# Tensor engine's entry into the expert loop: the wait on the row-scatter semaphore and the warm-up matmuls after it

A Trainium2 kernel in raw Bass, reviewed for correctness before it was run.

## The reference

~~~python
import numpy as np
import jax
import jax.numpy as jnp
def _softmax(x, axis=-1):
    return jax.nn.softmax(x, axis=axis)
def _gelu(x):
    return jax.nn.gelu(x, approximate=True)
def _silu(x):
    return jax.nn.silu(x)
def _sigmoid(x):
    return jax.nn.sigmoid(x)
def _layernorm(x, axis=-1, eps=1e-05):
    m = jnp.mean(x, axis=axis, keepdims=True)
    v = jnp.var(x, axis=axis, keepdims=True)
    return (x - m) / jnp.sqrt(v + eps)
def _scatter_add(tgt, idx, src, axis=0):
    return tgt.at[idx].add(src)
def _segment_sum(src, seg, n):
    return jax.ops.segment_sum(src, seg, n)
kernel_name = 'mk_perceiver_d1_seqx_r8_d2a0ea'
def setup_inputs(seed: int=0):
    np.random.seed(seed)
    _w = jnp.asarray
    def _rec_inputs():
        import jax
        import jax.numpy as jnp
        _rk = jax.random.key(seed)
        x = -0.0003929 + 0.9999 * jax.random.normal(jax.random.fold_in(_rk, 1), (128, 32, 128), jnp.float32)
        _lenS = 32 - jax.random.randint(jax.random.fold_in(_rk, 7), (128,), 0, max(1, 32 // 4) + 1, jnp.int32)
        _lenS2 = 257 - jax.random.randint(jax.random.fold_in(_rk, 8), (128,), 0, max(1, 257 // 4) + 1, jnp.int32)
        _ctx_768P = jax.random.normal(jax.random.fold_in(_rk, 11), (128, 16, 96), jnp.float32)
        _ctx_768c = jax.random.dirichlet(jax.random.fold_in(_rk, 511), 0.3 * jnp.ones((16,), jnp.float32), (128, 257))
        _ctx_768t = jnp.einsum('bsk,bkd->bsd', _ctx_768c, _ctx_768P)
        _ctx_768t = _ctx_768t * jax.lax.rsqrt(jnp.mean(jnp.square(_ctx_768t)) + 1e-12) * 0.953939
        ctx_768 = -0.00055796 + 0.999787 * (_ctx_768t + 0.3 * jax.random.normal(jax.random.fold_in(_rk, 611), (128, 257, 96), jnp.float32))
        return (x, ctx_768)
    x, ctx_768 = _rec_inputs()
    def _L0_xattn_setup():
        import jax, jax.numpy as jnp
        import numpy as np
        HEADS = 16
        DIM_HEAD = 64
        SCALE = DIM_HEAD ** (-0.5)
        key = jax.random.key(seed)
        ks = jax.random.split(key, 6)
        B, N, C = (4, 512, 128)
        M, Cc = (64, 96)
        inner = HEADS * DIM_HEAD
        s = lambda d: d ** (-0.5)
        return {'x': jax.random.normal(ks[0], (B, N, C), jnp.float32), 'context': jax.random.normal(ks[1], (B, M, Cc), jnp.float32), 'Wq': jax.random.normal(ks[2], (C, inner), jnp.float32) * s(C), 'Wk': jax.random.normal(ks[3], (Cc, inner), jnp.float32) * s(Cc), 'Wv': jax.random.normal(ks[4], (Cc, inner), jnp.float32) * s(Cc), 'Wo': jax.random.normal(ks[5], (inner, C), jnp.float32) * s(inner), 'bo': jnp.zeros((C,), jnp.float32)}
    _L0_xattn_all = _L0_xattn_setup()
    _L0_xattn_in = {k: v for k, v in _L0_xattn_all.items() if k in ('Wq', 'Wk', 'Wv', 'Wo', 'bo')}
    del _L0_xattn_all
    def _L0_attn_setup():
        import jax, jax.numpy as jnp
        import numpy as np
        B, T, C, H = (4, 256, 128, 16)
        D = C // H
        def _wkv_parallel(k, v, exp_w, exp_u):
            Tn = k.shape[1]
            exp_k = jnp.exp(k)
            exp_ek_v = exp_k * v
            t_idx = jnp.arange(Tn, dtype=k.dtype)
            log_alpha = jnp.log(exp_w)
            alpha_pow = jnp.exp(t_idx[None, :, None, None] * log_alpha)
            alpha_next_pow = alpha_pow * exp_w
            f_a = exp_ek_v / alpha_next_pow
            f_b = exp_k.sum(-1, keepdims=True) / alpha_next_pow
            cs_a = jnp.cumsum(f_a, axis=1)
            cs_b = jnp.cumsum(f_b, axis=1)
            zero_a = jnp.zeros_like(cs_a[:, :1])
            zero_b = jnp.zeros_like(cs_b[:, :1])
            excl_a = jnp.concatenate([zero_a, cs_a[:, :-1]], axis=1)
            excl_b = jnp.concatenate([zero_b, cs_b[:, :-1]], axis=1)
            state_a = jnp.nan_to_num(alpha_pow * excl_a, nan=0.0, posinf=0.0)
            state_b = jnp.nan_to_num(alpha_pow * excl_b, nan=0.0, posinf=0.0)
            exp_u_k = exp_u * exp_k
            num = state_a + exp_u_k * v
            den = jnp.maximum(state_b + exp_u_k.sum(-1, keepdims=True), 1e-06)
            return num / den
        key = jax.random.key(seed)
        ks = jax.random.split(key, 10)
        s = 1.0 / np.sqrt(C)
        return {'x': jax.random.normal(ks[0], (B, T, C), jnp.float32), 'mix_k': jax.random.uniform(ks[1], (1, 1, C), jnp.float32), 'mix_v': jax.random.uniform(ks[2], (1, 1, C), jnp.float32), 'mix_r': jax.random.uniform(ks[3], (1, 1, C), jnp.float32), 'W_key': jax.random.normal(ks[4], (C, C), jnp.float32) * s, 'W_value': jax.random.normal(ks[5], (C, C), jnp.float32) * s, 'W_receptance': jax.random.normal(ks[6], (C, C), jnp.float32) * s, 'W_output': jax.random.normal(ks[7], (C, C), jnp.float32) * s, 'time_decay': jax.random.normal(ks[8], (H,), jnp.float32) - 5.0, 'time_first': jax.random.normal(ks[9], (H,), jnp.float32)}
    _L0_attn_all = _L0_attn_setup()
    _L0_attn_in = {k: v for k, v in _L0_attn_all.items() if k in ('mix_k', 'mix_v', 'mix_r', 'W_key', 'W_value', 'W_receptance', 'W_output', 'time_decay', 'time_first')}
    del _L0_attn_all
    def _L0_ffn_setup():
        import jax, jax.numpy as jnp
        import numpy as np
        D_MODEL, D_FF, N_EXP = (128, 512, 8)
        key = jax.random.key(seed)
        ks = jax.random.split(key, 8)
        s = lambda fan_in: 1.0 / np.sqrt(fan_in)
        x = jax.random.normal(ks[0], (4, 256, D_MODEL), dtype=jnp.float32)
        Wr = jax.random.uniform(ks[1], (N_EXP, D_MODEL), jnp.float32, -s(D_MODEL), s(D_MODEL))
        br = jax.random.uniform(ks[2], (N_EXP,), jnp.float32, -s(D_MODEL), s(D_MODEL))
        W1 = jax.random.uniform(ks[3], (N_EXP, D_FF, D_MODEL), jnp.float32, -s(D_MODEL), s(D_MODEL))
        b1 = jax.random.uniform(ks[4], (N_EXP, D_FF), jnp.float32, -s(D_MODEL), s(D_MODEL))
        W2 = jax.random.uniform(ks[5], (N_EXP, D_MODEL, D_FF), jnp.float32, -s(D_FF), s(D_FF))
        b2 = jax.random.uniform(ks[6], (N_EXP, D_MODEL), jnp.float32, -s(D_FF), s(D_FF))
        return {'x': x, 'Wr': Wr, 'br': br, 'W1': W1, 'b1': b1, 'W2': W2, 'b2': b2}
    _L0_ffn_all = _L0_ffn_setup()
    _L0_ffn_in = {k: v for k, v in _L0_ffn_all.items() if k in ('Wr', 'br', 'W1', 'b1', 'W2', 'b2')}
    del _L0_ffn_all
    return {'x': x, 'ctx_768': ctx_768, 'L0_xattn_Wq': _L0_xattn_in['Wq'], 'L0_xattn_Wk': _L0_xattn_in['Wk'], 'L0_xattn_Wv': _L0_xattn_in['Wv'], 'L0_xattn_Wo': _L0_xattn_in['Wo'], 'L0_xattn_bo': _L0_xattn_in['bo'], 'L0_attn_mix_k': _L0_attn_in['mix_k'], 'L0_attn_mix_v': _L0_attn_in['mix_v'], 'L0_attn_mix_r': _L0_attn_in['mix_r'], 'L0_attn_W_key': _L0_attn_in['W_key'], 'L0_attn_W_value': _L0_attn_in['W_value'], 'L0_attn_W_receptance': _L0_attn_in['W_receptance'], 'L0_attn_W_output': _L0_attn_in['W_output'], 'L0_attn_time_decay': _L0_attn_in['time_decay'], 'L0_attn_time_first': _L0_attn_in['time_first'], 'L0_ffn_Wr': _L0_ffn_in['Wr'], 'L0_ffn_br': _L0_ffn_in['br'], 'L0_ffn_W1': _L0_ffn_in['W1'], 'L0_ffn_b1': _L0_ffn_in['b1'], 'L0_ffn_W2': _L0_ffn_in['W2'], 'L0_ffn_b2': _L0_ffn_in['b2']}
def reference(x, ctx_768, L0_xattn_Wq, L0_xattn_Wk, L0_xattn_Wv, L0_xattn_Wo, L0_xattn_bo, L0_attn_mix_k, L0_attn_mix_v, L0_attn_mix_r, L0_attn_W_key, L0_attn_W_value, L0_attn_W_receptance, L0_attn_W_output, L0_attn_time_decay, L0_attn_time_first, L0_ffn_Wr, L0_ffn_br, L0_ffn_W1, L0_ffn_b1, L0_ffn_W2, L0_ffn_b2):
    import jax
    import jax.numpy as jnp
    def _L0_xattn_ref(x, context, Wq, Wk, Wv, Wo, bo):
        import jax, jax.numpy as jnp
        import numpy as np
        HEADS = 16
        DIM_HEAD = 64
        SCALE = DIM_HEAD ** (-0.5)
        B, N, _ = x.shape
        M = context.shape[1]
        q = (x @ Wq).reshape(B, N, HEADS, DIM_HEAD).transpose(0, 2, 1, 3)
        k = (context @ Wk).reshape(B, M, HEADS, DIM_HEAD).transpose(0, 2, 1, 3)
        v = (context @ Wv).reshape(B, M, HEADS, DIM_HEAD).transpose(0, 2, 1, 3)
        dots = jnp.einsum('bhnd,bhmd->bhnm', q, k) * SCALE
        attn = jax.nn.softmax(dots, axis=-1)
        out = jnp.einsum('bhnm,bhmd->bhnd', attn, v)
        out = out.transpose(0, 2, 1, 3).reshape(B, N, HEADS * DIM_HEAD)
        return out @ Wo + bo
    def _L0_attn_ref(x, mix_k, mix_v, mix_r, W_key, W_value, W_receptance, W_output, time_decay, time_first):
        import jax, jax.numpy as jnp
        import numpy as np
        B, T, C, H = (4, 256, 128, 16)
        D = C // H
        def _wkv_parallel(k, v, exp_w, exp_u):
            Tn = k.shape[1]
            exp_k = jnp.exp(k)
            exp_ek_v = exp_k * v
            t_idx = jnp.arange(Tn, dtype=k.dtype)
            log_alpha = jnp.log(exp_w)
            alpha_pow = jnp.exp(t_idx[None, :, None, None] * log_alpha)
            alpha_next_pow = alpha_pow * exp_w
            f_a = exp_ek_v / alpha_next_pow
            f_b = exp_k.sum(-1, keepdims=True) / alpha_next_pow
            cs_a = jnp.cumsum(f_a, axis=1)
            cs_b = jnp.cumsum(f_b, axis=1)
            zero_a = jnp.zeros_like(cs_a[:, :1])
            zero_b = jnp.zeros_like(cs_b[:, :1])
            excl_a = jnp.concatenate([zero_a, cs_a[:, :-1]], axis=1)
            excl_b = jnp.concatenate([zero_b, cs_b[:, :-1]], axis=1)
            state_a = jnp.nan_to_num(alpha_pow * excl_a, nan=0.0, posinf=0.0)
            state_b = jnp.nan_to_num(alpha_pow * excl_b, nan=0.0, posinf=0.0)
            exp_u_k = exp_u * exp_k
            num = state_a + exp_u_k * v
            den = jnp.maximum(state_b + exp_u_k.sum(-1, keepdims=True), 1e-06)
            return num / den
        Bn, Tn, Cn = x.shape
        x_prev = jnp.pad(x, ((0, 0), (1, 0), (0, 0)))[:, :-1]
        k = (x * mix_k + x_prev * (1.0 - mix_k)) @ W_key.T
        v = (x * mix_v + x_prev * (1.0 - mix_v)) @ W_value.T
        r = jax.nn.sigmoid((x * mix_r + x_prev * (1.0 - mix_r)) @ W_receptance.T)
        k4 = k.reshape(Bn, Tn, H, D)
        v4 = v.reshape(Bn, Tn, H, D)
        exp_w = jnp.exp(-jnp.exp(time_decay)).reshape(1, 1, H, 1)
        exp_u = jnp.exp(time_first).reshape(1, 1, H, 1)
        wkv = _wkv_parallel(k4, v4, exp_w, exp_u).reshape(Bn, Tn, Cn)
        return r * wkv @ W_output.T
    def _L0_ffn_ref(x, Wr, br, W1, b1, W2, b2):
        import jax, jax.numpy as jnp
        import numpy as np
        D_MODEL, D_FF, N_EXP = (128, 512, 8)
        B, S, D = x.shape
        xf = x.reshape(-1, D)
        logits = xf @ Wr.T + br
        expert_idx = jnp.argmax(logits, axis=-1)
        h = jax.nn.relu(jnp.einsum('td,efd->etf', xf, W1) + b1[:, None, :])
        y = jnp.einsum('etf,edf->etd', h, W2) + b2[:, None, :]
        out = y[expert_idx, jnp.arange(xf.shape[0])]
        return out.reshape(B, S, D)
    x = x + _L0_xattn_ref(_layernorm(x, axis=-1), ctx_768, L0_xattn_Wq, L0_xattn_Wk, L0_xattn_Wv, L0_xattn_Wo, L0_xattn_bo)
    x = x + _L0_attn_ref(_layernorm(x, axis=-1), L0_attn_mix_k, L0_attn_mix_v, L0_attn_mix_r, L0_attn_W_key, L0_attn_W_value, L0_attn_W_receptance, L0_attn_W_output, L0_attn_time_decay, L0_attn_time_first)
    x = x + _L0_ffn_ref(_layernorm(x, axis=-1), L0_ffn_Wr, L0_ffn_br, L0_ffn_W1, L0_ffn_b1, L0_ffn_W2, L0_ffn_b2)
    return x
_drawn_inputs = setup_inputs
def setup_inputs(seed=0):
    import zlib
    import numpy as np
    out = dict(_drawn_inputs(seed))
    spreads = {'L0_xattn_bo': (0.0, 0.1)}
    factors = {'L0_attn_mix_k': 3.364,
     'L0_attn_mix_v': 2.957,
     'L0_attn_mix_r': 3.138,
     'L0_attn_time_decay': 7.86,
     'L0_attn_time_first': 2.749,
     'L0_ffn_b1': 3.193}
    for name, (base, spread) in spreads.items():
        noise = np.random.default_rng([zlib.crc32(name.encode()), seed]).standard_normal(out[name].shape)
        drawn = base * np.exp(spread * noise) if base else spread * noise
        out[name] = jnp.asarray(drawn.astype(out[name].dtype))
    for name, factor in factors.items():
        out[name] = (out[name] * factor).astype(out[name].dtype)
    return out
~~~

## The kernel before

This version passed the check below.

Parts that the change does not touch are left out, as marked.

~~~python
from contextlib import ExitStack
import concourse.bass as bass
from concourse import mybir
ALU = mybir.AluOpType
ACT = mybir.ActivationFunctionType
AX = mybir.AxisListType
F32 = mybir.dt.float32
F16 = mybir.dt.float16
I32 = mybir.dt.int32
U32 = mybir.dt.uint32
P = 128
EPS = 1e-5
FMAX = 3.4028234663852886e38
def wait(eng, sem, value):
    if isinstance(value, int) and value <= 0:
        return
    eng.wait_ge(sem, value)
class Chain:
    def __init__(self, eng, sem):
        self.eng, self.sem, self.base, self.count = eng, sem, 0, 0
    def at(self, base):
        self.base, self.count = base, 0
# ... lines 23 to 29 left out
def perceiver_layer_kernel(nc, x, ctx, ctxT, WqT, WkT, WvT, Wo, bo, mixT, W4T, WrT, br, W1T, b1T_d, W2T, b2, out):
    B, N, C = x.shape
    _, M, CC = ctx.shape
    HD = WqT.shape[0]
    H = 16
    D = HD // H
    SCALE = float(D) ** -0.5
    TOK = B * N
    G = TOK // P
    GB = P // N
    QT = H * N // P
    Q = H * N
    MC = M // P
    LAST = M - 1
    assert M == MC * P + 1 and Q == 512
    NP2 = 2
    CH = 8
    CT = G // CH
    SEQ = CT * GB
    T = CT * P
    E = WrT.shape[1]
    FF = W1T.shape[2]
    FC = FF // P
    HS = C // H
    R3 = 3
    MG = 2
    MS = MG * GB
    MT = MG * P
    MCH = G // MG
    LR = R3 * QT
    RW = C + 3
    SUB = 2
    TR = SUB * P
    NT = TOK // TR + E - 1
    UN = 4
    XN = 2 * UN
    PK = 8
    NK = -(-NT // PK)
    NL = NK * PK
    FAR = 1 << 20
    CAP = TOK // TR
    FR = 9
    NBLK = E * CAP + NT - CAP
    NBLK += -NBLK * TR % (2 * FR * P) // TR
    NF = NBLK * TR // (FR * P)
    GA = G * 3 // 4
    UA = GA // CT
    top = ExitStack()
    def sb(name, shape, dt=F32):
        return top.enter_context(nc.sbuf_tensor(name, shape, dt))
    def sem(name):
        return top.enter_context(nc.semaphore(name))
    with top:
        psum = top.enter_context(nc.psum_tensor("bank", [P, 8, 512], F32))
        bank = [psum[:, i, :] for i in range(8)]
        R = sb("R", [P, G, RW])
        X = R[:, :, 0:C]
# ... lines 87 to 104 left out
        NQ = 4
        GQ = G // NQ
# ... lines 107 to 218 left out
        s_te = sem("s_te")
        s_sorted = sem("s_sorted")
        s_route = sem("s_route")
        s_f = {n: sem("f_" + n) for n in ("xn", "xT", "xc", "lg", "rt")}
# ... lines 223 to 229 left out
        def asb(name, shape, dt=F32):
            return arena.enter_context(nc.sbuf_tensor(name, shape, dt))
# ... lines 232 to 246 left out
        Z = asb("Z", [P, NP2, GB, QT, CC], F16)
        MP = M + 1
# ... lines 249 to 263 left out
        wqT = warena.enter_context(nc.sbuf_tensor("wqT", [P, H // 2, P], F32))
        wkT = warena.enter_context(nc.sbuf_tensor("wkT", [P, H // 2, CC], F32))
        wvT = warena.enter_context(nc.sbuf_tensor("wvT", [P, H // 2, CC], F32))
        wo_r = warena.enter_context(nc.sbuf_tensor("wo_r", [P, H // 2, C], F32))
# ... lines 268 to 286 left out
        def lsb(name, shape, dt=F32):
            return late.enter_context(nc.sbuf_tensor(name, shape, dt))
# ... lines 289 to 330 left out
        zdram = nc.dram_tensor("last_rows", [R3, B, CC], F16, kind="Internal").ap()
        SB = (0, 1, 2, 0)
        xt_dram = x.rearrange("(g b) n c -> (b n) g c", b=GB)
        out_rows = out.rearrange("b n c -> (b n) c")
        sorted_rows = nc.dram_tensor("sorted_rows", [NBLK * TR, RW], F32, kind="Internal").ap()
# ... lines 336 to 351 left out
        QB = (0, 1, 2, 3)
# ... lines 353 to 442 left out
        UNIT = {4: 1, 6: 2, 8: 3, 10: 4, 12: 5, 14: 6, 21: 7}
# ... lines 444 to 597 left out
        LB = (2, 4, 5, 6)
        UT = 2
# ... lines 600 to 1039 left out
        LIT = B // 8
# ... lines 1041 to 1146 left out
        def _(sp):
            GX = G // NQ
# ... lines 1149 to 1165 left out
            load_ctx(0, 0)
            load_ctx(1, 1)
            sp.dma_start(bob[:, :], bo.rearrange("(o c) -> o c", o=1).broadcast_to([P, C])).then_inc(s_bob, 16)
            sp.dma_start(wvT[:, :, :], WvT.rearrange("(a p) c -> p a c", p=P)).then_inc(s_wvo, 16)
            sp.dma_start(wo_r[:, :, :], Wo.rearrange("(a p) c -> p a c", p=P)).then_inc(s_wvo, 16)
            sp.wait_ge(s_ch, 2)
            for r, part in enumerate((c256h, c256h, c256l)):
                sp.dma_start(zdram[r], part[:, :]).then_inc(s_zd, 16)
            for i in range(1, NQ):
                load_x(i)
            sp.dma_start(w2T[:, :, :], W4T).then_inc(s_w2, 16)
            sp.dma_start(mix[:, :], mixT).then_inc(s_w2, 16)
            sp.wait_ge(s_zd, 16 * R3)
            sp.wait_ge(s_raw0, 2)
            load_z(0, 0)
            load_z(1, 1)
            sp.wait_ge(s_abl, 8)
            sp.dma_start(wrT[:, :], WrT).then_inc(s_rw, 16)
            sp.dma_start(brb[:, :], br.rearrange("(o e) -> o e", o=1).broadcast_to([P, E])).then_inc(s_rw, 16)
            sp.dma_start(b2r[:, :, :], b2.rearrange("(o e) d -> o e d", o=1).broadcast_to([2, E, C])).then_inc(s_b2, 16)
            sorted_fill = sorted_rows.rearrange("(f p k) c -> p f (k c)", p=P, k=FR)
            with sp.Fori(1, G // 2) as i:
                for par in range(NP2):
                    load_ctx(2 * i + par, par)
                    load_z(2 * i + par, par)
                    sp.wait_ge(s_ftab, 7)
                    sp.dma_start(sorted_fill[:, bass.ds(2 * i + (par - 2), 1), :],
                                 fill[:, :, :].rearrange("p (o k) c -> p o (k c)", o=1)).then_inc(s_fill, 16)
            sp.wait_ge(s_res, GB * G)
            sp.dma_start(b1T[:, :], b1T_d).then_inc(s_small, 16)
            for h in range(4):
                e2 = slice(E // 4 * h, E // 4 * (h + 1))
                sp.dma_start(w1r[:, e2, :], W1T[:, e2, :]).then_inc(s_w3r[h], 16)
                sp.dma_start(w2fr[:, e2, :], W2T[:, e2, :]).then_inc(s_w3r[h], 16)
            sp.wait_ge(s_te, 1)
            block_of = [sp.value_load(blki[0:1, s:s + 1], min_val=0, max_val=NBLK - 1) for s in range(NT)]
            sp.wait_ge(s_sorted, 16 * G)
            sorted_blocks = sorted_rows.rearrange("(t m p) c -> t p m c", p=P, m=SUB)
            for s in range(NT):
                u = s % XN
                wait(sp, s_t["xn"], s - XN + 1)
                wait(sp, s_t["out"], s - XN + 1)
                sp.dma_start(xs[:, u, :, :], sorted_blocks[bass.ds(block_of[s], 1), :, :, :].rearrange("o p m c -> p (o m) c"))\
                    .then_inc(s_xs[u], 16)
            for u in range(UN):
                sp.wait_ge(s_store[u], 16 * SUB * len(range(u, NT, UN)))
        @block.gpsimd
        def _(pool):
            nc.gpsimd.memset(identf[:, :], 0.0).then_inc(s_id, 1)
            nc.gpsimd.memset(one[:, :], 1.0).then_inc(s_id, 1)
            pool.wait_ge(s_id, 2)
            nc.gpsimd.affine_select(out=identf[:, :], in_=identf[:, :], compare_op=ALU.not_equal, fill=1.0,
                                    base=0, pattern=[[-1, P]], channel_multiplier=1).then_inc(s_const, 1)
            for i, value in enumerate((EPS, -0.5, 1.5)):
                nc.gpsimd.memset(consts[:, i, :], value).then_inc(s_m["zero"], 1)
            pool.wait_ge(s_const, 1)
            nc.gpsimd.tensor_copy(ident[:, :], identf[:, :]).then_inc(s_const, 1)
            nc.gpsimd.memset(e12p[:, :, :], 0.0).then_inc(s_raw0, 1)
            pool.wait_ge(s_m["zero"], 3)
            pool.wait_ge(s_const, 2)
            pool_rstd1(0)
            pool.wait_ge(s_c256, 16)
            nc.gpsimd.tensor_copy(c256h[:, :], c256[:, :]).then_inc(s_ch, 1)
            pool.wait_ge(s_ch, 1)
            nc.gpsimd.tensor_tensor(c256l[:, :], c256[:, :], c256h[:, :], ALU.subtract).then_inc(s_ch, 1)
            nc.gpsimd.memset(Z[:, :, :, :, :], 0.0).then_inc(s_raw0, 1)
            for b in range(GB - 1):
                pool.wait_ge(s_ctxT[0], 16)
                pool_cT(b, b, 0, b)
            pool.wait_ge(s_ctx[0], 16)
            for b in range(GB - 1):
                pool_prep(b, b, 0, b)
            pool_bo(0)
            pipeline(nc.gpsimd, pool_step)
            drain(pool_norm2, LIT, 5, 7)
            wait(nc.gpsimd, s_b2, 16)
            nc.gpsimd.memset(b2p[:, :, :], 0.0).then_inc(s_b2p, 1)
            nc.gpsimd.tensor_copy(b2h[:, :, :], b2r[:, :, :]).then_inc(s_b2p, 1)
            wait(nc.gpsimd, s_b2p, 2)
            nc.gpsimd.tensor_tensor(b2l[:, :, :], b2r[:, :, :], b2h[:, :, :], ALU.subtract).then_inc(s_b2p, 1)
            wait(nc.gpsimd, s_b2p, 3)
            nc.gpsimd.tensor_copy(b2p[0:2, :, :], b2l[:, :, :]).then_inc(s_b2p, 1)
            wait(nc.gpsimd, s_b2p, 4)
            nc.gpsimd.tensor_copy(b2p[0:1, :, :], b2h[0:1, :, :]).then_inc(s_b2p, 1)
            pool.wait_ge(s_res, GB * G)
            nc.gpsimd.iota(kk[:, :, :], pattern=[[CAP * TR, E], [TR, CAP]], base=0, channel_multiplier=0,
                           allow_small_or_imprecise_dtypes=True).then_inc(s_ftab, 1)
            nc.gpsimd.iota(ti[:, :, :], pattern=[[1, NL], [0, E]], base=0, channel_multiplier=0,
                           allow_small_or_imprecise_dtypes=True).then_inc(s_ftab, 1)
            nc.gpsimd.iota(si[:, :], pattern=[[1, NL]], base=0, channel_multiplier=0,
                           allow_small_or_imprecise_dtypes=True).then_inc(s_ftab, 1)
            nc.gpsimd.memset(cnt[:, 0, :], 0.0).then_inc(s_ftab, 1)
            pool.wait_ge(s_fill, 16 * NF)
            for half, (a, b) in enumerate(((0, GA), (GA, G))):
                pool.wait_ge(s_row, 3 + 2 * half)
                pool.wait_ge(s_pos, half + 1)
                for g in range(a, b):
                    nc.gpsimd.indirect_dma_start(sorted_rows, bass.IndirectOffsetOnAxis(ap=pos[:, g:g + 1], axis=0),
                                                 R[:, g, :], None, bounds_check=NBLK * TR - 1).then_inc(s_sorted, 16)
            pool.wait_ge(s_te, 1)
            def pool_tile(it, u, expert):
                s = UN * it + u
                if exists(s - 2, NT):
                    v = (u - 2) % UN
                    wait(pool, s_t["out"], s - 1)
                    for m in range(SUB):
                        nc.gpsimd.indirect_dma_start(out_rows, bass.IndirectOffsetOnAxis(ap=idx[:, v, m:m + 1], axis=0),
                                                     yout[:, v, m, :], None, bounds_check=TOK - 1, oob_is_err=False)\
                            .then_inc(s_store[v], 16)
            over_tiles(pool, pool_tile, routed=False)
        @block.scalar
        def _(act):
            for k in range(4):
                act.wait_ge(s_ab, k + 1)
                nc.scalar.activation(heads(Ahi, k), bank[4 + k][:, 0:4 * CC].rearrange("p (a c) -> p a c", a=4), ACT.Copy,
                                     scale=SCALE).then_inc(s_abh, 1)
            act_x1h(0)
            act.wait_ge(s_ctxT[0], 16)
            for b in range(GB - 1):
                act_cT(b, b, 0, b)
            for c in range(GB):
                act_q(c, 0, c, QB[c])
            pipeline(nc.scalar, act_step)
            act_unit_x3T(UA - 1)
            act_unit_x3T(UA)
            drain(act_step, LIT, 5, 7)
            drain(act_step, LIT + 1, -1, 5)
            def act_w(ks):
                for k in ks:
                    dst, src = ((W1h, w1r), (W2h, w2fr))[k % 2]
                    act.wait_ge(s_w3r[k // 4], 32)
                    nc.scalar.activation(dst[:, k // 2, :], src[:, k // 2, :], ACT.Copy).then_inc(s_w3h, 1)
            act_w(range(2 * E))
            drain(act_step, LIT + 1, 5, 7)
            drain(act_step, LIT + 2, -1, 7)
            act_unit_x3T(UA + 1)
            act_std(GA, G, 1)
            act.wait_ge(s_te, 1)
            act.wait_ge(s_f["lg"], CH)
            def act_tile(it, u, expert):
                s = UN * it + u
                if exists(s, NT):
                    v = u % 2
                    e = expert(u)
                    wait(act, s_t["hl"], s - 1)
                    act.wait_ge(s_small, 16)
                    for f in range(FC):
                        if f % SUB == 0:
                            wait(act, s_t["h"], SUB * s + f // SUB + 1)
                        last = nc.scalar.activation(hr[:, v, f, :], h_bank(v, f), ACT.Relu, bias=b1T[:, bass.ds(FC * e + f, 1)])
                    last.then_inc(s_t["hr"], 1)
                if exists(s + 2, NT):
                    wait(act, s_t["h"], SUB * (s + 1))
                    wait(act, s_t["xT"], s + 3)
                    nc.scalar.activation(xsh[:, u % 2, :], bank[0][:, 0:TR], ACT.Copy).then_inc(s_t["xh"], 1)
                if exists(s, NT):
                    wait(act, s_t["y"], s - 3)
                    wait(act, s_t["hr"], s + 1)
                    nc.scalar.activation(hh[:, u % UN, :, :], hr[:, u % 2, :, :], ACT.Copy).then_inc(s_t["hh"], 1)
            over_tiles(act, act_tile)
        def pe_warm(count, b=2):
            for _ in range(count):
                nc.tensor.matmul(bank[b][:, 0:P], identf[:, :], identf[:, :], start=True, stop=True)
        @block.tensor
        def _(pe):
            pe.wait_ge(s_const, 2)
            pe_warm(16)
            pe.wait_ge(s_w, 32)
            for k in range(4):
                for a in range(4):
                    lo, pair = (k % 2) * D, k // 2 * 4 + a
                    last = nc.tensor.matmul(bank[4 + k][:, a * CC:(a + 1) * CC], wqT[lo:lo + D, pair, :],
                                            wkT[lo:lo + D, pair, :], start=True, stop=True)
                last.then_inc(s_ab, 1)
            pe_warm(10)
            pe.wait_ge(s_xn1, 1)
            pe_norm_T(0, 3, s_x1T)
            pe_warm(6)
            pe.wait_ge(s_abl, 4)
            pe.wait_ge(s_x1l, 1)
            for c in range(GB):
                pe_q(c, c, slice(0, P), QB[c], 0)
            pipeline(nc.tensor, pe_step)
            pe.wait_ge(s_res, GB * G)
            drain(pe_step, LIT, 5, 6)
            pe_unit_logits(UA - 1)
            pe_unit_T(UA)
            pe_unit_logits(UA)
            drain(pe_step, LIT, 6, 7)
            drain(pe_step, LIT + 1, -1, 1)
            pe_rank(0, GA, 0)
            drain(pe_step, LIT + 1, 1, 7)
            drain(pe_step, LIT + 2, -1, 5)
            pe_warm(8, 7)
            drain(pe_step, LIT + 2, 5, 6)
            pe_unit_T(UA + 1)
            pe_unit_logits(UA + 1)
            pe_rank(GA, G, 1)
            pe.wait_ge(s_f["lg"], CH)
            pe.wait_ge(s_te, 1)
            pe.wait_ge(s_sorted, 16 * G)
            pe_warm(20)
            def pe_tile(it, u, expert):
                s = UN * it + u
                v = u % 2
                if exists(s, NT):
                    e = expert(u)
                    wait(pe, s_t["xl"], s + 1)
                    wait(pe, s_t["hr"], s - 1)
                    pe.wait_ge(s_w3l, 2 * E)
                    for f in range(FC):
                        for k, (w, a) in enumerate(((W1h, xsh), (W1h, xsl), (W1l, xsh))):
                            last = nc.tensor.matmul(h_bank(v, f),
                                                    w[:, bass.ds(e, 1), f * P:(f + 1) * P].rearrange("p o c -> p (o c)"),
                                                    a[:, v, :], start=(k == 0), stop=(k == 2))
                        if f % SUB == SUB - 1:
                            last.then_inc(s_t["h"], 1)
                if exists(s + 2, NT):
                    wait(pe, s_t["xn"], s + 3)
                    wait(pe, s_t["xl"], s + 2)
                    for m in range(SUB):
                        last = nc.tensor.transpose(bank[0][:, m * P:(m + 1) * P], xsn[:, v, m, :], identf[:, :])
                    last.then_inc(s_t["xT"], 1)
                if exists(s - 2, NT):
                    e = expert(u - 2)
                    wait(pe, s_t["hl"], s - 1)
                    wait(pe, s_t["out"], s - 2)
                    pe.wait_ge(s_w3l, 2 * E)
                    wait(pe, s_b2p, 5)
                    for m in range(SUB):
                        nc.tensor.matmul(bank[6 + m][:, 0:C], onesh[:, :],
                                         b2p[:, bass.ds(e, 1), :].rearrange("p o c -> p (o c)"), start=True, stop=False)
                    for f in range(FC):
                        for k, (a, w) in enumerate(((hh, W2h), (hl, W2h), (hh, W2l))):
                            for m in range(SUB):
                                last = nc.tensor.matmul(bank[6 + m][:, 0:C], a[:, (u - 2) % UN, f, m * P:(m + 1) * P],
                                                        w[:, bass.ds(e, 1), f * P:(f + 1) * P].rearrange("p o c -> p (o c)"),
                                                        start=False, stop=(f == FC - 1 and k == 2))
                    last.then_inc(s_t["y"], 1)
            over_tiles(pe, pe_tile)
        def dve_w(ks):
            for k in ks:
                hi, lo = ((W1h, W1l), (W2h, W2l))[k % 2]
                wait(nc.vector, s_w3h, k + 1)
                src = (w1r, w2fr)[k % 2]
                nc.vector.tensor_tensor(lo[:, k // 2, :], src[:, k // 2, :], hi[:, k // 2, :], ALU.subtract)\
                    .then_inc(s_w3l, 1)
        @block.vector
        def _(dve):
            dve_moments1(range(GQ))
            for k in range(4):
                dve.wait_ge(s_abh, k + 1)
                nc.vector.scalar_tensor_tensor(heads(Alo, k), bank[4 + k][:, 0:4 * CC].rearrange("p (a c) -> p a c", a=4),
                                               SCALE, heads(Ahi, k), ALU.mult, ALU.subtract).then_inc(s_abl, 1)
                if k == 0:
                    dve_norm1(0)
            dve_x1l(0)
            for c in range(GB):
                dve_q(c, 0, c, QB[c])
            pipeline(nc.vector, dve_step)
            drain(dve_step, LIT, 5, 6)
            mix_states(nc.vector, LIT, 5)
            drain(dve_step, LIT, 6, 7)
            dve_offsets(0, GA, 0)
            for i in range(3, UA):
                dve_unit_logits(i)
            dve_add_offsets(0, GA, 0)
            dve_hot(0, GA)
            dve.wait_ge(s_ftab, 11)
            dve_rank(0, GA, 0)
            mix_dx(nc.vector, LIT + 1, 0)
            mix_xm(nc.vector, LIT + 1, 1)
            drain(dve_step, LIT + 1, -1, 2)
            mix_out(nc.vector, LIT + 1, 1)
            for j in range(2, 6):
                dve_step(LIT + 1, j)
                mix_states(nc.vector, LIT + 1, j)
            drain(dve_step, LIT + 1, 6, 7)
            drain(dve_step, LIT + 2, -1, 2)
            mix_out(nc.vector, LIT + 2, 1)
            drain(dve_step, LIT + 2, 2, 7)
            dve_var(GA, G, 1)
            dve_rstd(GA, G, 1)
            dve_offsets(GA, G, 1)
            dve_unit_logits(UA)
            dve_unit_logits(UA + 1)
            dve_add_offsets(GA, G, 1)
            dve_hot(GA, G)
            dve_rank(GA, G, 1)
            r = rank
            r.link(nc.vector.tensor_tensor(gt[:, :, :], run[:, G, :].unsqueeze(2).broadcast_to([P, E, CAP]), kk[:, :, :],
                                           ALU.is_gt))
            r.link(nc.vector.tensor_reduce(tiles[:, :], gt[:, :, :], AX.X, ALU.add))
            r.mark(nc.vector.tensor_scalar(spare[:, :], tiles[:, :], -1.0, float(CAP), ALU.mult, ALU.add))
            r.link(nc.vector.tensor_tensor_scan(ends[:, :], onesr[:, 0:E], tiles[:, :], 0.0, ALU.mult, ALU.add))
            r.link(nc.vector.tensor_tensor(ge[:, :, :], ti[:, :, :], ends[:, :].unsqueeze(1).broadcast_to([P, NL, E]),
                                           ALU.is_ge))
            r.link(nc.vector.tensor_tensor(gew[:, :, :], ge[:, :, :], spare[:, :].unsqueeze(1).broadcast_to([P, NL, E]),
                                           ALU.mult))
            r.link(nc.vector.tensor_reduce(blkf[:, :], gew[:, :, :], AX.X, ALU.add))
            r.link(nc.vector.tensor_tensor(blki[:, :], blkf[:, :], si[:, :], ALU.add))
            r.link(nc.vector.tensor_reduce(te[:, :], ge[:, :, :], AX.X, ALU.add))
            r.link(nc.vector.tensor_scalar(tep[:, :], te[:, :], float(E - 1), None, ALU.min))
            digit = lambda k: tep[:, k:NL:PK]
            r.link(nc.vector.tensor_copy(pkf[:, :], digit(PK - 1)))
            for k in range(PK - 2, -1, -1):
                r.link(nc.vector.scalar_tensor_tensor(pkf[:, :], pkf[:, :], float(E), digit(k), ALU.mult, ALU.add))
            nc.vector.tensor_copy(pk[:, :], pkf[:, :]).then_inc(s_te, 1)
            dve_w(range(0, 2 * E))
            dve.wait_ge(s_te, 1)
            def dve_tile(it, u, expert):
                s = UN * it + u
                if exists(s + 2, NT):
                    v = u % 2
                    wait(dve, s_t["h"], SUB * (s + 1))
                    wait(dve, s_t["xh"], s + 3)
                    nc.vector.tensor_tensor(xsl[:, v, :], bank[0][:, 0:TR], xsh[:, v, :], ALU.subtract)\
                        .then_inc(s_t["xl"], 1)
                if exists(s - 2, NT):
                    w, x = (u - 2) % UN, (s - 2) % XN
                    wait(dve, s_xs[x], 16 * ((s - 2) // XN + 1))
                    wait(dve, s_store[w], 16 * SUB * (it + (u - 2) // UN))
                    nc.vector.tensor_copy(idx[:, w, :], xs[:, x, :, C])
                    wait(dve, s_t["y"], s - 1)
                    nc.vector.tensor_tensor(yout[:, w, :, :], psum[:, 6:6 + SUB, 0:C], xs[:, x, :, 0:C], ALU.add)\
                        .then_inc(s_t["out"], 1)
                if exists(s + 3, NT):
                    v, w = (u + 1) % 2, (s + 3) % XN
                    wait(dve, s_xs[w], 16 * ((s + 3) // XN + 1))
                    wait(dve, s_t["xT"], s + 2)
                    for m in range(SUB):
                        last = nc.vector.tensor_scalar(xsn[:, v, m, :], xs[:, w, m, 0:C], xs[:, w, m, C + 1:C + 2],
                                                       xs[:, w, m, C + 2:C + 3], ALU.subtract, ALU.mult)
                    last.then_inc(s_t["xn"], 1)
                if exists(s, NT):
                    wait(dve, s_t["y"], s - 3)
                    wait(dve, s_t["hh"], s + 1)
                    nc.vector.tensor_tensor(hl[:, u % UN, :, :], hr[:, u % 2, :, :], hh[:, u % UN, :, :], ALU.subtract)\
                        .then_inc(s_t["hl"], 1)
            over_tiles(dve, dve_tile, routed=False)
_OUTS = [((128, 32, 128), 'float32')]
def kernel(**inputs):
    import numpy as _np
    import concourse.bacc as _bacc
    from concourse import mybir as _mybir
    from concourse.bass_utils import run_bass_kernel_spmd as _run
    given = {k: _np.asarray(v) for k, v in inputs.items()}
    ctx = given['ctx_768']
    B, M, CC = ctx.shape
    C = given['x'].shape[2]
    main = ctx[:, :M - 1].reshape(B, (M - 1) // 2, 2, CC).transpose(0, 3, 2, 1).reshape(B, CC, M - 1)
    w1, w2 = given['L0_ffn_W1'], given['L0_ffn_W2']
    E, FF, _ = w1.shape
    FC = FF // C
    per_channel = [given[f'L0_attn_mix_{n}'].reshape(C) for n in 'kvr']
    per_channel += [_np.repeat(given[f'L0_attn_time_{n}'], C // given['L0_attn_time_decay'].shape[0]) for n in ('decay', 'first')]
    laid = [
        given['x'], ctx, _np.concatenate([main, ctx[:, M - 1, :, None]], axis=2),
        given['L0_xattn_Wq'].T, given['L0_xattn_Wk'].T, given['L0_xattn_Wv'].T, given['L0_xattn_Wo'], given['L0_xattn_bo'],
        _np.stack(per_channel, axis=1),
        _np.stack([given[f'L0_attn_W_{n}'].T for n in ('key', 'value', 'receptance', 'output')], axis=1),
        given['L0_ffn_Wr'].T, given['L0_ffn_br'],
        w1.transpose(2, 0, 1), given['L0_ffn_b1'].reshape(E * FC, C).T,
        w2.transpose(2, 0, 1).reshape(FC, C, E, C).transpose(1, 2, 0, 3).reshape(C, E, FF), given['L0_ffn_b2'],
    ]
    nc = _bacc.Bacc("TRN2", target_bir_lowering=False, num_devices=1)
    arrays, args = {}, []
    for i, a in enumerate(laid):
        a = _np.ascontiguousarray(a)
        arrays[f"in_{i}_dram"] = a
        args.append(nc.dram_tensor(f"in_{i}_dram", a.shape, _mybir.dt.from_np(a.dtype), kind="ExternalInput").ap())
    for i, (shape, dtype) in enumerate(_OUTS):
        dt = _mybir.dt.from_np(_np.dtype(dtype))
        args.append(nc.dram_tensor(f"out_{i}_dram", shape, dt, kind="ExternalOutput").ap())
    perceiver_layer_kernel(nc, *args)
    r = _run(nc, [arrays], core_ids=[0])
    return r.results[0]["out_0_dram"]
~~~

## The change

The tensor engine idles while routed rows are scattered to DRAM and the first expert tiles are loaded back, so its clock gate may drop. This version releases it when thirty of the thirty-two row scatters have been counted and then runs fifteen throwaway matmuls instead of twenty. The warm-up should overlap the end of the scatter and finish nearer the first real transpose. The loads that consume the scattered rows still wait for all scatters.

~~~diff
--- before.py
+++ after.py
@@ -1362,10 +1362,10 @@
             pe_unit_logits(UA + 1)
             pe_rank(GA, G, 1)
             pe.wait_ge(s_f["lg"], CH)
             pe.wait_ge(s_te, 1)
-            pe.wait_ge(s_sorted, 16 * G)
-            pe_warm(20)
+            pe.wait_ge(s_sorted, 16 * (G - 2))
+            pe_warm(15)
             def pe_tile(it, u, expert):
                 s = UN * it + u
                 v = u % 2
                 if exists(s, NT):
~~~

## The check

The check is the build for the chip, then a run in the instruction-level simulator with its race detector on. The run must end, and the outputs must be finite and agree with the reference within bounds. The ways it can end:

A. it passes
B. a data race: two accesses to the same memory (SBUF, PSUM or DRAM) that nothing orders, a PSUM bank conflict among them
C. a semaphore race: a wait that different increments can meet, or an increment or clear that is not ordered with a wait and can change what the wait sees
D. deadlock or hang: instructions wait on each other for ever, whether the build finds the cycle, the simulator stops, or the run times out
E. NaN or inf turns up in an output or on the way
F. wrong values: finite, but they differ from the reference by more than the check allows
G. a read of memory that was never written or still holds another tile's data, or an access out of bounds
H. the build refuses the kernel: no space, an operand or instruction that the hardware rules do not allow, or a check of the builder such as low-precision accumulation
I. the chip stops the program with an error

## The review, before the run

**Sizes.** TOK = 128·32 = 4096, so G = 32, GA = 24 and GB = 4. `16 * G` is 512 and `16 * (G - 2)` is 480.

**Data behind the weakened wait.** PE never reads `sorted_rows`. SP reads it into `xs`, and SP still has `sp.wait_ge(s_sorted, 16 * G)`. DVE normalises `xs` into `xsn` after `s_xs[w]`, and PE transposes only after `wait(pe, s_t["xn"], s + 3)`. The first real PE operation is therefore still ordered behind all 32 scatters by SP, then `s_xs`, then DVE, then `s_t["xn"]`. No stale row can reach an expert.

**PSUM bank 2.** `pe_warm(15)` writes `bank[2][:, 0:P]`, and bank 2 is also in `LB`, the logits banks. DVE reads the logits in `dve_unit_logits`, which precedes its increment of `s_te`. PE keeps `pe.wait_ge(s_te, 1)` and `pe.wait_ge(s_f["lg"], CH)`. The rank results are likewise consumed before `s_te`. The removed part of the `s_sorted` wait guarded no bank. Later h matmuls come after the warm-ups in PE program order. Nothing reads the warm-up result, and `identf` was written long before.

**Count of warm-ups.** `pe_warm` has no semaphore update, so 15 in place of 20 changes no count. Each matmul has `start=True, stop=True`, so no accumulation group stays open.

**Liveness.** Pool issues 24 + 8 = 32 indirect DMAs, each `.then_inc(s_sorted, 16)`, for a final value of 512. A wait for 480 is satisfiable whenever the old one was. Between the scatters Pool does not wait for anything that PE does after this wait, so the earlier release adds no cycle.

**The semaphore itself.** This place deserves the least trust. The scatters are issued in two runs by `for g in range(a, b)`, with no wait on completion between them. Between the halves Pool waits only on `s_row` and `s_pos`, which say nothing about finished DMAs. Up to 32 transfers may be in flight and all add to one semaphore.

At 512 the wait has one meaning: every increment has landed. At 480 it does not. Any 30 completed DMAs out of 32 give 480, and so do partial increments spread over more than 30. The Trainium skill's "DMA: Bandwidth & Descriptors" states that a transfer's engines finish independently. It also says that a shared count can be filled by a later transfer before an earlier one has landed, and it asks for one semaphore per in-flight slot. Issue order on Pool's queue is therefore not completion order, and nothing says which increments satisfy this wait.

The visible rest of the kernel avoids this form. `s_xs[u]` and `s_store[u]` are per slot, and `s_w3r[h]` is per quarter. `s_fill` is awaited at its total `16 * NF`, `s_zd` at `16 * R3`, and the final store wait is a full count per slot. The changed line is the only visible wait on a strict part of a group of concurrent DMA increments.

No data hangs on the ambiguity, so values stay right in any completion order. A detector that checks semaphore waits for a unique set of increments would still object. It would stay quiet only if it takes Pool's DMAs on one queue as completing in order, or reports only conflicting memory accesses.

**Other classes.** Shapes, dtypes, allocations and the instruction set in use are unchanged, so the build should accept the kernel. Numerics are untouched because the warm-up output is overwritten by `start=True` work.

Chances: A 32%, B 3%, C 61%, D 1%, E 0.5%, F 1%, G 0.5%, H 0.5%, I 0.5%.

Forecast: C

## The result

The version failed with a semaphore race.

~~~text
SemaphoreRace: PE (I-8644) waits for semaphore $216 s_sorted >= 480, which can be met by Pool (I-1677) (incremented it to 16), Pool (I-1680) (incremented it to 32), Pool (I-1683) (incremented it to 48), Pool (I-1686) (incremented it to 64), Pool (I-1689) (incremented it to 80), Pool (I-1692) (incremented it to 96), Pool (I-1695) (incremented it to 112), Pool (I-1698) (incremented it to 128), Pool (I-1701) (incremented it to 144), Pool (I-1704) (incremented it to 160), Pool (I-1707) (incremented it to 176), Pool (I-1710) (incremented it to 192), Pool (I-1713) (incremented it to 208), Pool (I-1716) (incremented it to 224), Pool (I-1719) (incremented it to 240), Pool (I-1722) (incremented it to 256), Pool (I-1725) (incremented it to 272), Pool (I-1728) (incremented it to 288), Pool (I-1731) (incremented it to 304), Pool (I-1734) (incremented it to 320), Pool (I-1737) (incremented it to 336), Pool (I-1740) (incremented it to 352), Pool (I-1743) (incremented it to 368), Pool (I-1746) (incremented it to 384), Pool (I-1751) (incremented it to 400), Pool (I-1754) (incremented it to 416), Pool (I-1757) (incremented it to 432), Pool (I-1760) (incremented it to 448), Pool (I-1763) (incremented it to 464), Pool (I-1766) (incremented it to 480) and also by Pool (I-1683) (incremented it to 48) [cut]
~~~

## The repair

A later version passed the same check. Against the failing version:

~~~diff
--- before.py
+++ after.py
@@ -1357,20 +1357,20 @@
             drain(pe_step, LIT + 1, 1, 7)
             drain(pe_step, LIT + 2, -1, 5)
             pe_warm(8, 7)
             drain(pe_step, LIT + 2, 5, 6)
             pe_unit_T(UA + 1)
             pe_unit_logits(UA + 1)
             pe_rank(GA, G, 1)
             pe.wait_ge(s_f["lg"], CH)
             pe.wait_ge(s_te, 1)
-            pe.wait_ge(s_sorted, 16 * (G - 2))
-            pe_warm(15)
+            pe.wait_ge(s_sorted, 16 * G)
+            pe_warm(10)
             def pe_tile(it, u, expert):
                 s = UN * it + u
                 v = u % 2
                 if exists(s, NT):
                     e = expert(u)
                     wait(pe, s_t["xl"], s + 1)
                     wait(pe, s_t["hr"], s - 1)
                     pe.wait_ge(s_w3l, 2 * E)
                     for f in range(FC):
~~~

## Why

The fault is the one line `pe.wait_ge(s_sorted, 16 * (G - 2))`. G = TOK / P = 4096 / 128 = 32, so the wait is for 480, while the scatters raise `s_sorted` to 512 in all.

The increments come from Pool: `for g in range(a, b)` runs over `(0, GA)` and `(GA, G)` with GA = 24. Each trip issues one `nc.gpsimd.indirect_dma_start(...)` with `.then_inc(s_sorted, 16)`. That makes 24 + 8 = 32 DMAs on one semaphore.

Between the two halves Pool waits on `s_row` and `s_pos` only, and within a half it waits on nothing. No line makes scatter g + 1 wait until scatter g has finished.

The tool's first list follows this layout. It holds 24 increments, from I-1677 (16) to I-1746 (384), three instruction numbers apart. A gap of five follows, then six more from I-1751 (400) to I-1766 (480). The wider gap falls after the 24th increment, where the code puts the two extra waits of the second half. The first list is therefore the scatters g = 0 to 29 in code order.

The message goes on with "and also by" a set whose first printed member is I-1683, the third scatter. In that set I-1677 and I-1680 are not at the front. The rest is cut, but the arithmetic gives a candidate: g = 2 to 31 is also 30 scatters, and 30 · 16 = 480. Any 30 of the 32 reach 480 when completion order is free. The wait can be met by different increments, and the detector reports exactly that.

A wait for 512 has no such choice. Only 32 increments of 16 exist, so the value is reached only when all have landed. `sp.wait_ge(s_sorted, 16 * G)` on SP is this form and is not the wait the message names.

The repair has two changed lines.

- `pe.wait_ge(s_sorted, 16 * G)` removes the fault. It cures the ambiguity, because one set of increments alone can now meet the wait. It also gives up the early release that the smaller value was meant to buy.
- `pe_warm(10)` has nothing to do with the race. `pe_warm` issues matmuls without a semaphore update. The version with 20 warm-ups and the full wait passed, and so did the one with 10 and the full wait.

An early release on 30 chosen scatters could put their increments on a semaphore of their own, awaited at its full 480. That form was not run. Dropping PE's `s_sorted` wait and starting the warm-ups after `s_te` was not run either.

The evidence does not settle which other sets the cut message lists. It also does not show whether any other fault lay behind this one in the failing version; the passing repair, which restores the full wait, suggests none in the code both share.

## On a chip

By the code shown, harm to the result is unlikely: the wait only decides when throwaway matmuls into `bank[2]` start, and the scattered rows reach PE through SP's full wait, `s_xs` and `s_t["xn"]`. The skill page on DMA says that the engines of DMAs in flight finish independently, so the scatters that have landed at the release could vary from run to run, but by the code shown that alters timing, not values. Nothing was run on a chip, and parts of the kernel are left out.

## The review in hindsight

The review named the cause and the letter. The deciding step was to ask what the number means: "At 512 the wait has one meaning: every increment has landed. At 480 it does not." It backed this by finding no completion wait between the scatters, noting that `s_row` and `s_pos` "say nothing about finished DMAs". Its statement that any 30 of 32 completions give 480 matches the tool's two lists as far as they are printed.

It also kept two questions apart. It traced the data through SP, DVE and `s_t["xn"]` and found it safe, yet did not let that safety close the question of the semaphore. The 32% left on a pass rested on whether the detector takes one queue's DMAs as completing in order, or reports only conflicting memory accesses. The message answers both for these Pool DMAs: it reports a semaphore race, and it gives as possible a second set whose first printed member is the third scatter. There is no real flaw to name.

## What to carry to other kernels

When a change lowers a wait below the full count of a semaphore that several DMAs raise, ask which increments can add up to the new value. If the DMAs are not held apart by completion waits, issue order on one queue does not choose among them, and the partial count is ambiguous even when no data depends on it. Wait for the full total, which is what passed here; the skill page on DMA advises one semaphore per in-flight slot.
